# A change to a kernel

A Trainium2 kernel in raw Bass. Each change is traced through the code before it is run; then its result is given, and at the end why.

## The inputs

The reference program's inputs, by name, type and shape:

~~~text
x: float32 [6250, 64]
src: int32 [206250]
dst: int32 [206250]
edge_attr_64: float32 [206250, 64]
L0_gnn_u: float32 [16, 32]
L0_gnn_W1: float32 [128, 128]
L0_gnn_b1: float32 [128]
L0_gnn_W2: float32 [128, 128]
L0_gnn_b2: float32 [128]
L0_gnn_Wa: float32 [128, 224]
L0_gnn_ba: float32 [128]
L0_gnn_Wb: float32 [64, 128]
L0_gnn_bb: float32 [64]
~~~

## The kernel

This version passes the check below. Parts that the changes do not touch are left out, as marked.

~~~python
import concourse.bass as bass
from concourse import mybir
from contextlib import ExitStack
N, E, D, H, DU = 6250, 206250, 64, 128, 32
P = 128
TILE = 128
TPG = 4
GE = TILE * TPG
RING = 8
NG = -(-E // GE)
NT = NG * TPG
PAIRS = -(-NG // 2)
WIN = 64
GPP = 4
RB = -(-N // (P * 2)) * 2
NROWS = P * RB
RU = -(-N // P)
NKEPT = P * RU
RCH = 4
NCH = -(-RB // RCH)
HALVES = [(0, 7), (7, NCH)]
C = H + 1
SCRAP = N
GRING, GLEAD = 4, 3
NACC = 3
ZLEAD = 4
OLAG = 8
NSETS = 4
ZQ = 5
ZFIRST, ZMID = 9, 2
ZAFTER = (0, 1, 1, 1, 1, 1, 2, 2)
EPS = 1e-5
assert ZFIRST + ZMID + sum(ZAFTER) == ZQ * NSETS and NG <= P * GPP and N + P < NROWS and N + WIN <= NROWS
def chunk_rows(c0, c1):
    return RCH * c0, min(RCH * c1, RB)
def kept_rows(c0, c1):
    return RCH * c0, min(RCH * c1, RU)
LAST_SORTED = 370
NBIN = RU
LO = P
BA = 7
CAP = 4
OVER = 32
SLOTS = NBIN * CAP + OVER
PW = 2 * P
W = C + 1
BLOCK = 32
QLAG, VREAD, VBC, VMASK, VSUM, VLAG = 6, 7, 6, 7, 8, 5
ODD = 192
NS = ODD * TPG
PACK = 16
NPACK = NS // PACK
MAGIC = 12582912.0
PAIR = 2
UNITS = -(-NBIN // PAIR)
UNIT_RING = 2
def is_sorted(g):
    return 2 < g < LAST_SORTED and g % 2 == 1
def is_plain(g):
    return 0 <= g < NG and not is_sorted(g)
PLAIN = [g for g in range(NG) if is_plain(g)]
BINNED = [g for g in range(NG) if is_sorted(g)]
PLAIN_NO = {g: n for n, g in enumerate(PLAIN)}
BINNED_NO = {g: n for n, g in enumerate(BINNED)}
NH = len(BINNED)
BLOCKS = [BINNED[k:k + BLOCK] for k in range(0, NH, BLOCK)]
# ... lines 67 to 79 left out
SCATTER, SCATTERS = scatter_table()
def unit_steps():
    at = {}
    firsts = [block[-1] + VREAD + 2 for block in BLOCKS]
    for k in range(len(BLOCKS)):
        for q in range(UNITS):
            span = firsts[k + 1] - firsts[k] if k + 1 < len(BLOCKS) else UNITS
            even = 2 if span >= 2 * UNITS else 1
            s = firsts[k] + even * (span * q // (even * UNITS))
            at.setdefault(s, []).append((k, q))
    return at
UNITS_AT = unit_steps()
STEPS = max(max(UNITS_AT) + 2, NG + VSUM + 1)
CONSTS = 16
DERIVED = 8
XBB_STEP = 200
UNIT_NO = {kq: n for n, kq in enumerate(kq for s in sorted(UNITS_AT) for kq in UNITS_AT[s])}
def units_until(s):
    return sum(len(u) for at, u in UNITS_AT.items() if at <= s)
def arrived(m):
    order = sorted(UNIT_NO, key=UNIT_NO.get)[:m + 1]
    return sum(unit_bins(q)[1] for n, (_, q) in enumerate(order) if n % UNIT_RING == m % UNIT_RING)
def unit_bins(q):
    return PAIR * q, min(PAIR, NBIN - PAIR * q)
assert LO * NBIN == NKEPT >= N and P < SLOTS <= PW and NG + max(VSUM, VLAG) < STEPS and LAST_SORTED <= 2 * ODD
assert NBIN == BA * BA and PACK * BA <= P and NS % (4 * PACK) == 0 and max(len(u) for u in UNITS_AT.values()) == 1
def build(nc, x, src_cols, dst_cols, src_rows, dst_rows, ea, u, w1t, b1, w2t, b2, wat, ba, wbt, bb, out):
    f32, bf16, i32, u16 = mybir.dt.float32, mybir.dt.bfloat16, mybir.dt.int32, mybir.dt.uint16
    ALU = mybir.AluOpType
    ACT = mybir.ActivationFunctionType
    AX = mybir.AxisListType
    ds = bass.ds
    table = nc.dram_tensor("p_table", (NROWS, H), f32, kind="Internal").ap()
    sums = [nc.dram_tensor(f"sums{k}", (NROWS, C), f32, kind="Internal").ap() for k in range(NSETS)]
    rows_src = nc.dram_tensor("rows_src", (P * GPP, GE), u16, kind="Internal").ap()
    rows_dst = nc.dram_tensor("rows_dst", (P * GPP, GE), bf16, kind="Internal").ap()
    slots = nc.dram_tensor("slots", (NH, SLOTS, TPG * W), f32, kind="Internal").ap()
    ctx = ExitStack()
    with ctx:
        def sb(name, shape, dt):
            return ctx.enter_context(nc.sbuf_tensor(name, shape, dt))
        def sem(name):
            return ctx.enter_context(nc.semaphore(name))
# ... lines 123 to 130 left out
        RW = GPP * GE
        KC = RCH * C
# ... lines 133 to 135 left out
        SQ = RB * D
        regA = sb("regA", [P, max(2 * RW + SQ, o3)], f32)
        src_ri = regA[:, 0:RW].bitcast(i32).rearrange("p (b e) -> p b e", e=GE)
        dst_ri = regA[:, RW:2 * RW].bitcast(i32).rearrange("p (b e) -> p b e", e=GE)
        sq = regA[:, 2 * RW:2 * RW + SQ].rearrange("p (r f) -> p r f", f=D)
        far = regA[:, 2 * RW:2 * RW + RW // 2].bitcast(bf16)
        R = regA[:, 0:o1].rearrange("p (q e) -> p q e", q=RING)
        scat = regA[:, o1:o2].rearrange("p (s t c) -> p s t c", s=4, c=C)
        X = regA[:, o2:o3].rearrange("p (s t f) -> p s t f", s=GRING, f=H)
        SA = regA[:, 0:NACC * NSETS * KC].rearrange("p (s k c) -> p s k c", s=NACC, k=NSETS)
        regB = sb("regB", [P, max(RB * H, NBIN * C)], f32)
        p_sb = regB[:, 0:RB * H].rearrange("p (r f) -> p r f", f=H)
        acc = regB[:, 0:NBIN * C].rearrange("p (b c) -> p b c", c=C)
        WC = 4 * GE + 2 * TPG * PW + 4 * TPG * W + UNIT_RING * PAIR * TPG * (W + LO)
        regC = sb("regC", [P, WC], f32)
        def parts():
            at = [0]
            def take(width):
                at[0] += width
                assert at[0] <= WC
                return regC[:, at[0] - width:at[0]]
            return take
        take = parts()
        srcI = take(NT).bitcast(i32)
        quot = take(NS)
        A1 = take(NS * BA // 2).bitcast(bf16).rearrange("p (a c) -> p a c", c=BA)
        A2 = take(NS * BA // 2).bitcast(bf16).rearrange("p (a c) -> p a c", c=BA)
        spill = take(4 * PACK * BA).bitcast(bf16).rearrange("p (s a c) -> p s a c", s=2, a=4)
        take = parts()
        S = take(4 * GE).rearrange("p (s t e) -> p s t e", s=4, t=TPG)
        perm = take(2 * TPG * PW).rearrange("p (s t c) -> p s t c", s=2, t=TPG)
        slot_sb = take(4 * TPG * W).rearrange("p (s h t c) -> p s h t c", s=2, h=2, t=TPG)
        BR = take(UNIT_RING * PAIR * TPG * W).rearrange("p (s b t c) -> p s b t c", s=UNIT_RING, b=PAIR, t=TPG)
        oh2 = take(2 * PAIR * TPG * LO).rearrange("p (s b t c) -> p s b t c", s=2, b=PAIR, t=TPG)
        take = parts()
        s2 = take(KC)
        s1 = take(2 * KC).rearrange("p (k c) -> p k c", k=2)
        agg = take(2 * GE).rearrange("p (s r f) -> p s r f", s=2, f=H)
        aggT = take(2 * GE).rearrange("p (s e) -> p s e", s=2)
        zT = take(2 * GE).rearrange("p (s e) -> p s e", s=2)
        binF = sb("binF", [P, NS], f32)
        unitF = sb("unitF", [P, NS], f32)
        src16 = sb("src16", [P, GPP, GE], u16)
        dstR = sb("dstR", [P, GPP, GE], bf16)
        srcF = sb("srcF", [P, NT], f32)
        dB, sB = dstR, src16
        toscrap = sb("toscrap", [P, NT], f32)
        base = sb("base", [1, P * GPP], i32)
        L = sb("L", [P, RING, H], f32)
        h1 = sb("h1", [P, 2, GE], f32)
        h2 = sb("h2", [P, 2, TPG, W], f32)
        cnt = sb("cnt", [P, RING, TPG], f32)
        extra = sb("extra", [P, 2, TPG], f32)
        idx = sb("idx", [P, RING, TPG], i32)
        gidx = sb("gidx", [P, GRING, TPG], i32)
        A = sb("A", [P, 2, TPG, NBIN], bf16)
        rank = sb("rank", [P, 2, TPG], f32)
        over = sb("over", [P, 2, TPG], bf16)
        V = sb("V", [P, 2, W], f32)
        vS = sb("vS", [P, 2, TILE], f32)
        vcnt = sb("vcnt", [P, 2], f32)
        vextra = sb("vextra", [P, 2], f32)
        vidx = sb("vidx", [P, 4], i32)
        vscat = sb("vscat", [P, 2, C], f32)
        gext = sb("gext", [P, TPG], f32)
        gsc = sb("gsc", [P, 2, TPG], i32)
        prefix = sb("prefix", [P, P], bf16)
        bins = sb("bins", [P, NBIN], f32)
        ranks = sb("ranks", [P, CAP], f32)
        overs = sb("overs", [P, OVER], f32)
        lows = sb("lows", [P, PAIR, LO], f32)
        same = sb("same", [PACK * BA, PACK, BA], f32)
        row16 = sb("row16", [PACK * BA, PACK], bf16)
        full = sb("full", [PACK, 1], f32)
        over16 = sb("over16", [PACK, NPACK], f32)
        spilt = sb("spilt", [PACK * BA, NPACK], bf16)
        zeros = sb("zeros", [P, NROWS // P // ZQ * C], f32)
        ident = sb("ident", [P, P], f32)
        tri = sb("tri", [P, P], f32)
        onesf = sb("onesf", [P, P], f32)
        onesb = sb("onesb", [P, P], bf16)
        winrow = sb("winrow", [P, 1], f32)
        oh_row = sb("oh_row", [P, 1], f32)
        scrapc = sb("scrapc", [P, 1], f32)
        epsc = sb("epsc", [P, 1], f32)
        midc = sb("midc", [P, 4], f32)
        w1x = sb("w1x", [P, 2, H], f32)
        w2 = sb("w2", [H, H], f32)
        wax = sb("wax", [P, 2, H], f32)
        waa = sb("waa", [H, H], f32)
        wau = sb("wau", [DU, H], f32)
        wb = sb("wb", [H, D], f32)
        u0 = sb("u0", [DU, 1], f32)
        b1b = sb("b1b", [P, H], f32)
        b2b = sb("b2b", [P, H], f32)
        b2w = sb("b2w", [P, 2, H], f32)
        b2p = sb("b2p", [P, 3, H], bf16)
        b2R = sb("b2R", [P, TPG, H], bf16)
        bac = sb("bac", [H, 1], f32)
        biasz = sb("biasz", [H, 1], f32)
        bbb = sb("bbb", [P, D], f32)
        stat = sb("stat", [P, 5, RB], f32)
        viol = sb("viol", [P, 6], f32)
        mode = sb("mode", [1, 1], i32)
        rc = sb("rc", [P, 2, RCH], f32)
        bank = ctx.enter_context(nc.psum_tensor("bank", [P, 8, 512], f32))
        psRank = bank[:, 0, 0:TPG * NBIN]
        psOver = bank[:, 0, TPG * NBIN:TPG * NBIN + TPG]
        psVrow = bank[:, 0, 256:256 + TILE]
        psVsum = bank[:, 1, PAIR * C:(PAIR + 1) * C]
        psUnit = bank[:, 1, 0:PAIR * C]
        def psL1(s):
            return bank[:, 2 + s, :]
        def psL2(s):
            return bank[:, 4 + s, :]
        psSum = bank[:, 6:8, 0:2 * C]
        def psSlot(t):
            return bank[:, 6 + t % 2, 0:2 * W].rearrange("p (h c) -> p h c", h=2)
        def psZ(c):
            return bank[:, (2, 3, 6, 7)[c % 4], :]
# ... lines 256 to 324 left out
        vextra_ready = sem("vextra_ready")
        vidx_ready = sem("vidx_ready")
        vsum_done = sem("vsum_done")
        vscat_ready = sem("vscat_ready")
        unit_in = [sem(f"unit_in{k}") for k in range(UNIT_RING)]
        oh2_ready = sem("oh2_ready")
# ... lines 331 to 356 left out
        def wait(eng, s, value):
            if value > 0:
                eng.wait_ge(s, value)
        def landed(eng, g, t):
            if (g, t) in SCATTER:
                k, n = SCATTER[g, t]
                eng.wait_ge(added[k], 16 * (n + 1))
        def summed(eng, g):
            if is_plain(g):
                eng.wait_ge(sum_done, PLAIN_NO[g] + 1)
            elif is_sorted(g):
                eng.wait_ge(slot_done, TPG * (BINNED_NO[g] + 1))
        @block.sync
        def _(sp):
# ... lines 371 to 384 left out
            def zero(k):
                q = k % ZQ
                sp.dma_start(sums[k // ZQ][q * NROWS // ZQ:(q + 1) * NROWS // ZQ, :].rearrange("(p b) c -> p (b c)", p=P), zeros[:, :]).then_inc(set_zeroed[k // ZQ], 16)
            def store_p(n):
                c0, c1 = HALVES[n]
                r0, r1 = kept_rows(c0, c1)
                sp.wait_ge(p_ready, c1)
                sp.dma_start(table_v[:, r0:r1, :], p_sb[:, r0:r1, :]).then_inc(table_stored, 16)
# ... lines 393 to 409 left out
            for s in range(STEPS):
# ... lines 411 to 437 left out
                if is_sorted(s - VREAD):
                    n = BINNED_NO[s - VREAD]
                    sp.wait_ge(slot_out[n % 2], 32 * (n // 2 + 1))
                    wait(sp, vsum_done, n - 1)
                    wait(sp, vidx_ready, n - 1)
                    sp.dma_start(V[:, n % 2, :], slots[n, SLOTS - OVER:SLOTS, :].rearrange("o (t c) -> (o t) c", t=TPG)).then_inc(v_in[n % 2], 16)
                for k, q in UNITS_AT.get(s, ()):
# ... lines 445 to 455 left out
            for k in range(NSETS):
                sp.wait_ge(added[k], 16 * SCATTERS[k])
            sums_v = [sums[k][0:NKEPT, :].rearrange("(p r) c -> p (r c)", p=P) for k in range(NSETS)]
            out_v = out[0:NKEPT, :].rearrange("(p r) f -> p r f", p=P)
            for c in range(NCH + OLAG):
# ... lines 461 to 472 left out
        def _(pool):
# ... lines 474 to 508 left out
            G = nc.gpsimd
            bstep = [0]
            def whole(ins):
                bstep[0] += 1
                ins.then_inc(bin_step, 1)
                pool.wait_ge(bin_step, bstep[0])
            def floored(to, of, by):
                whole(G.tensor_scalar(to, of, 1.0 / by, -(by - 1) / (2.0 * by), ALU.mult, ALU.add))
                whole(G.tensor_scalar(to, to, MAGIC, None, ALU.add))
                whole(G.tensor_scalar(to, to, MAGIC, None, ALU.subtract))
            pool.wait_ge(src_cols_in, 16)
            G.tensor_copy(srcF[:, :], srcI[:, :]).then_inc(srcF_ready, 1)
# ... lines 521 to 523 left out
            floored(quots, odd, NBIN)
            whole(G.tensor_scalar(quots, quots, -float(NBIN), None, ALU.mult))
            G.tensor_tensor(binF[:, :].rearrange("p (i t) -> p i t", t=TPG), quots, odd, ALU.add).then_inc(binF_ready, 1)
            pool.wait_ge(binF_ready, 1)
            floored(quot, binF[:, :], BA)
            G.tensor_scalar(unitF[:, :], quot, -float(BA), None, ALU.mult).then_inc(digits_ready, 1)
            pool.wait_ge(digits_ready, 1)
            G.tensor_tensor(unitF[:, :], unitF[:, :], binF[:, :], ALU.add).then_inc(digits_ready, 1)
# ... lines 532 to 537 left out
            for k in range(3):
                whole(G.tensor_scalar(b2w[:, k % 2, :] if k < 2 else b2b[:, :], b2p[:, k, :], ident[:, k:k + 1], None, ALU.mult))
            whole(G.tensor_tensor(b2w[:, 0, :], b2w[:, 0, :], b2w[:, 1, :], ALU.add))
            whole(G.tensor_tensor(b2w[:, 0, :], b2w[:, 0, :], b2b[:, :], ALU.add))
# ... lines 542 to 544 left out
            nought = pool.alloc_register("nought")
            bound = pool.alloc_register("bound")
            pool.wait_ge(zeroed, 1)
            pool.reg_load(nought, zeros[0:1, 0:1].bitcast(i32))
            pool.reg_add(bound, nought, NROWS - 1)
            last_row = pool.alloc_register("last_row")
            pool.reg_add(last_row, nought, NROWS - 1)
            def gather(n):
                s = n % GRING
                wait(pool, gathered[s], 16 * TPG * (n // GRING))
                wait(pool, l1_done, n - GRING + 1)
                nc.gpsimd.dma_start(gidx[:, s, :], dst_cols[:, TPG * n:TPG * (n + 1)]).then_inc(gidx_ready, 16)
                pool.wait_ge(gidx_ready, 16 * (n + 1))
                for t in range(TPG):
                    nc.gpsimd.indirect_dma_start(out=X[:, s, t, :], out_offset=None, in_=table,
                                                 in_offset=bass.IndirectOffsetOnAxis(ap=gidx[:, s, t:t + 1], axis=0), bounds_check=last_row).then_inc(gathered[s], 16)
            def general_masks(g, steps=[0]):
                n = BINNED_NO[g]
                def linked(ins):
                    steps[0] += 1
                    ins.then_inc(gstep, 1)
                    pool.wait_ge(gstep, steps[0])
                nc.gpsimd.dma_start(gB[:, :], rows_src[g].partition_broadcast(P)).then_inc(gB_in, 16)
                pool.wait_ge(gB_in, 16 * (n + 1))
                wait(pool, slot_done, TPG * (n - 1))
                for t in range(TPG):
                    col = srcF[:, TPG * g + t:TPG * g + t + 1]
                    linked(nc.gpsimd.tensor_scalar(gS[:, n % 2, t, :], gB[:, t * TILE:(t + 1) * TILE], col, None, ALU.is_equal))
                    linked(nc.gpsimd.tensor_tensor(gS[:, n % 2, t, :], gS[:, n % 2, t, :], tri[:, :], ALU.mult))
                w = TILE // 2
                linked(nc.gpsimd.tensor_tensor(gT[:, :, 0:w], gS[:, n % 2, :, 0:w], gS[:, n % 2, :, w:2 * w], ALU.add))
                while w > 1:
                    w //= 2
                    linked(nc.gpsimd.tensor_tensor(gT[:, :, 0:w], gT[:, :, 0:w], gT[:, :, w:2 * w], ALU.add))
                linked(nc.gpsimd.tensor_scalar(gext[:, :], gT[:, :, 0], 1.5, scrapc[:, :], ALU.is_gt, ALU.mult))
                for t in range(TPG):
                    linked(nc.gpsimd.tensor_scalar(gsc[:, n % 2, t:t + 1], gext[:, t:t + 1], srcF[:, TPG * g + t:TPG * g + t + 1], None, ALU.max))
                nc.gpsimd.sem_inc(gS_ready, 1)
            def scatter_all(g):
                n = BINNED_NO[g]
                pool.wait_ge(slot_ready, TPG * (n + 1))
                if g - 1 >= 0:
                    for k in range(NSETS):
                        before = sum(1 for (q, t), (kk, _) in SCATTER.items() if kk == k and (q < g if is_plain(q) else q + VLAG <= g))
                        wait(pool, added[k], 16 * before)
                for t in range(TPG):
                    nc.gpsimd.indirect_dma_start(out=sums[0], out_offset=bass.IndirectOffsetOnAxis(ap=gsc[:, n % 2, t:t + 1], axis=0),
                                                 in_=slot_sb[:, n % 2, 0, t, 0:C], in_offset=None, bounds_check=bound,
                                                 compute_op=ALU.add).then_inc(gadded, 16)
                    pool.wait_ge(gadded, 16 * (TPG * n + t + 1))
            def zeroed_before(g, t):
                k, n = SCATTER[g, t]
                if n == 0:
                    pool.wait_ge(set_zeroed[k], 16 * ZQ)
            def step(s, general):
                if general and 0 <= s + GLEAD < NG:
                    gather(s + GLEAD)
                if general and is_sorted(s + 2):
                    general_masks(s + 2)
                if s < 0:
                    return
                if is_sorted(s - VLAG):
                    g = s - VLAG
                    n = BINNED_NO[g]
                    k, before = SCATTER[g, 0]
                    wait(pool, added[k], 16 * before)
                    zeroed_before(g, 0)
                    pool.wait_ge(vidx_ready, n + 1)
                    pool.wait_ge(vscat_ready, n + 1)
                    nc.gpsimd.indirect_dma_start(out=sums[k], out_offset=bass.IndirectOffsetOnAxis(ap=vidx[:, n % 4:n % 4 + 1], axis=0),
                                                 in_=vscat[:, n % 2, :], in_offset=None, bounds_check=bound,
                                                 compute_op=ALU.add).then_inc(added[k], 16)
                if is_plain(s):
                    n = PLAIN_NO[s]
                    for t in range(TPG):
                        k, before = SCATTER[s, t]
                        wait(pool, added[k], 16 * before)
                        zeroed_before(s, t)
                        if t == 0:
                            pool.wait_ge(idx_ready, n + 1)
                            pool.wait_ge(scat_ready, n + 1)
                        nc.gpsimd.indirect_dma_start(out=sums[k], out_offset=bass.IndirectOffsetOnAxis(ap=idx[:, n % RING, t:t + 1], axis=0),
                                                     in_=scat[:, n % 4, t, :], in_offset=None, bounds_check=bound,
                                                     compute_op=ALU.add).then_inc(added[k], 16)
                if general and is_sorted(s):
                    scatter_all(s)
            general = pool.value_load(mode[0:1, 0:1], min_val=0, max_val=1)
            with pool.If(general == 0):
                for s in range(NG + VLAG):
                    step(s, False)
            with pool.If(general == 1):
                pool.wait_ge(rows_stored, 32)
                for s in range(-GLEAD, NG + VLAG):
                    step(s, True)
        @block.scalar
        def _(act):
            act.dma_start(b2b[:, :], b2.partition_broadcast(P)).then_inc(b2_in, 16)
            act.dma_start(srcI[:, :], src_cols).then_inc(src_cols_in, 16)
            act.wait_ge(consts, CONSTS + DERIVED)
            for q in range(2):
                act.dma_start(wax[q * D:(q + 1) * D, q, :], wat[0:D, :]).then_inc(wz_in, 16)
            act.dma_start(waa[:, :], wat[D:D + H, :]).then_inc(wz_in, 16)
            act.dma_start(wau[:, :], wat[D + H:D + H + DU, :]).then_inc(wz_in, 16)
            act.dma_start(wb[:, :], wbt).then_inc(wz_in, 16)
            with nc.allow_non_contiguous_dma("two columns of a float per partition"):
                act.dma_start(u0[:, :], u[0:1, :].rearrange("a k -> k a")).then_inc(wz_in, 16)
                act.dma_start(bac[:, :], ba.rearrange("(k a) -> k a", a=1)).then_inc(wz_in, 16)
            act.dma_start(bbb[:, :], bb.partition_broadcast(P)).then_inc(wz_in, 16)
            act.wait_ge(ln_centred, 1)
            (a0, a1), (a2, a3) = [chunk_rows(c0, c1) for c0, c1 in HALVES]
            nc.scalar.activation(sq[:, a0:a1, :], h_sb[:, a0:a1, :], ACT.Square).then_inc(ln_squared, 1)
            act.wait_ge(ln_centred, 2)
            nc.scalar.activation(sq[:, a2:a3, :], h_sb[:, a2:a3, :], ACT.Square).then_inc(ln_squared, 1)
            act.wait_ge(ln_var, 1)
            nc.scalar.activation(stat[:, 2, a0:a1], stat[:, 1, a0:a1], ACT.Sqrt, bias=epsc[:, :], scale=1.0 / D).then_inc(ln_std, 1)
            act.wait_ge(ln_var, 2)
            nc.scalar.activation(stat[:, 2, a2:a3], stat[:, 1, a2:a3], ACT.Sqrt, bias=epsc[:, :], scale=1.0 / D).then_inc(ln_std, 1)
            act.wait_ge(src_rows_in, 16)
            nc.scalar.activation(src16[:, :, :], src_ri, ACT.Copy).then_inc(src16_ready, 1)
            for c in range(NCH):
                act.wait_ge(hT_psum, c + 1)
                r0, r1 = chunk_rows(c, c + 1)
                q = (r1 - r0) // 2
                nc.scalar.activation(hT[:, c, 0:q, :], bank[:, c % 2, 0:q * P].rearrange("p (q e) -> p q e", e=P), ACT.Copy).then_inc(hT_ready, 1)
            act.wait_ge(dstR_ready, 1)
            act.wait_ge(zeroed, 4)
            nc.scalar.activation(far, dstR[:, :, :].rearrange("p b e -> p (b e)"), ACT.Abs, bias=midc[:, 0:1]).then_inc(act_step, 1)
            act.wait_ge(act_step, 1)
            nc.scalar.activation(far, far, ACT.Relu, bias=midc[:, 1:2], accum_out=viol[:, 1:2]).then_inc(far_ready, 1)
            act.wait_ge(tiles_psum, 1)
            nc.scalar.activation(over16[:, :], bank[0:PACK, 2, 0:NPACK], ACT.Relu, bias=midc[0:PACK, 2:3], accum_out=full[0:PACK, 0:1]).then_inc(full_ready, 1)
            act.wait_ge(far_ready, 1)
            act.wait_ge(srcF_ready, 1)
            act.wait_ge(consts, CONSTS + DERIVED)
            nc.scalar.activation(toscrap[:, :], srcF[:, :], ACT.Identity, bias=scrapc[:, :], scale=-1.0).then_inc(toscrap_ready, 1)
            act.wait_ge(zb_psum, 1)
            nc.scalar.activation(biasz[:, :], bank[:, 6, 0:1], ACT.Identity, bias=bac[:, :]).then_inc(biasz_ready, 1)
            def evac_slots(g, t):
                n = BINNED_NO[g]
                act.wait_ge(slot_done, TPG * n + t + 1)
                if t == 0:
                    wait(act, slot_out[n % 2], 32 * (n // 2))
                nc.scalar.activation(slot_sb[:, n % 2, :, t, :], psSlot(t), ACT.Copy).then_inc(slot_ready, 1)
            for s in range(STEPS):
                if s < NG:
                    act.wait_ge(l1_done, s + 1)
                    wait(act, l2_done, s - 1)
                    nc.scalar.activation(h1[:, s % 2, :], psL1(s % 2), ACT.Relu).then_inc(h1_ready, 1)
                g = s - 2
                if is_plain(g):
                    n = PLAIN_NO[g]
                    act.wait_ge(sum_done, n + 1)
                    if n >= 4:
                        for t in range(TPG):
                            landed(act, PLAIN[n - 4], t)
                    nc.scalar.activation(scat[:, n % 4, :, :].rearrange("p (a t) c -> p a (t c)", a=2), psSum, ACT.Copy).then_inc(scat_ready, 1)
                if is_sorted(g):
                    evac_slots(g, 0)
                    evac_slots(g, 1)
                g = s - 1
                if 0 <= g < NG:
                    summed(act, g - 2)
                    if is_sorted(g):
                        nc.scalar.activation(h2[:, g % 2, :, C], srcF[:, TPG * g:TPG * (g + 1)], ACT.Copy).then_inc(key_ready, 1)
                    act.wait_ge(l2_done, g + 1)
                    nc.scalar.activation(h2[:, g % 2, :, 0:H], psL2(g % 2).rearrange("p (t f) -> p t f", t=TPG), ACT.Relu).then_inc(h2_ready, 1)
                if is_sorted(s - 2):
                    evac_slots(s - 2, 2)
                    evac_slots(s - 2, 3)
                if is_sorted(s - VSUM):
                    n = BINNED_NO[s - VSUM]
                    act.wait_ge(vsum_done, n + 1)
                    if n >= 2:
                        landed(act, BINNED[n - 2], 0)
                    nc.scalar.activation(vscat[:, n % 2, :], psVsum, ACT.Copy).then_inc(vscat_ready, 1)
            for c in range(NCH + 2):
                if c < NCH:
                    act.wait_ge(aggT_psum, c + 1)
                    if c >= 2:
                        act.wait_ge(z_psum, c - 1)
                    r0, r1 = kept_rows(c, c + 1)
                    w = (r1 - r0) * P
                    nc.scalar.activation(aggT[:, c % 2, 0:w], bank[:, c % 2, 0:w], ACT.Copy).then_inc(aggT_ready, 1)
                if 1 <= c <= NCH:
                    act.wait_ge(z_psum, c)
                    if c >= 3:
                        act.wait_ge(o_psum, c - 2)
                    r0, r1 = kept_rows(c - 1, c)
                    w = (r1 - r0) * P
                    nc.scalar.activation(zT[:, (c - 1) % 2, 0:w], psZ(c - 1)[:, 0:w], ACT.Relu, bias=biasz[:, :]).then_inc(z_ready, 1)
        @block.vector
        def _(dve):
            VE = nc.vector
            count = [0]
            def link(ins):
                count[0] += 1
                ins.then_inc(dve_step, 1)
                dve.wait_ge(dve_step, count[0])
            half = (WIN - 1) / 2
            VE.memset(zeros[:, :], 0.0).then_inc(zeroed, 1)
            VE.memset(epsc[:, :], EPS).then_inc(zeroed, 1)
            VE.memset(midc[:, 0:1], -half)
            VE.memset(midc[:, 1:2], -half - 0.5).then_inc(zeroed, 1)
            VE.memset(midc[:, 2:3], -float(NBIN * CAP + OVER))
            VE.memset(x_sb[:, RU:RB, :], 0.0)
            VE.memset(viol[:, :], 0.0).then_inc(zeroed, 1)
            for n, (c0, c1) in enumerate(HALVES):
                r0, r1 = chunk_rows(c0, c1)
                dve.wait_ge(x_in[n], 16)
                dve.wait_ge(zeroed, 4)
                link(VE.tensor_reduce(stat[:, 0, r0:r1], x_sb[:, r0:r1, :], axis=AX.X, op=ALU.add))
                link(VE.tensor_scalar(stat[:, 3, r0:r1], stat[:, 0, r0:r1], 1.0 / D, None, ALU.mult))
                VE.tensor_tensor(h_sb[:, r0:r1, :], x_sb[:, r0:r1, :], stat[:, 3, r0:r1].unsqueeze(2).broadcast_to([P, r1 - r0, D]), ALU.subtract).then_inc(ln_centred, 1)
            for n, (c0, c1) in enumerate(HALVES):
                r0, r1 = chunk_rows(c0, c1)
                dve.wait_ge(ln_squared, n + 1)
                VE.tensor_reduce(stat[:, 1, r0:r1], sq[:, r0:r1, :], axis=AX.X, op=ALU.add).then_inc(ln_var, 1)
            for n, (c0, c1) in enumerate(HALVES):
                r0, r1 = chunk_rows(c0, c1)
                dve.wait_ge(ln_std, n + 1)
                link(VE.reciprocal(stat[:, 4, r0:r1], stat[:, 2, r0:r1]))
                VE.scalar_tensor_tensor(out=h_sb[:, r0:r1, :], in0=h_sb[:, r0:r1, :], scalar=0.0, in1=stat[:, 4, r0:r1].unsqueeze(2).broadcast_to([P, r1 - r0, D]),
                                       op0=ALU.max, op1=ALU.mult).then_inc(h_ready, 1)
            dve.wait_ge(dst_rows_in, 16)
            VE.tensor_tensor(dstR[:, :, :], dst_ri, dst_ri[:, :, 0:1].broadcast_to([P, GPP, GE]), ALU.subtract).then_inc(dstR_ready, 1)
            dve.wait_ge(w1_in, 48)
            for c in range(NCH):
                dve.wait_ge(p_psum, c + 1)
                r0, r1 = chunk_rows(c, c + 1)
                VE.tensor_tensor(p_sb[:, r0:r1, :], bank[:, 2 + c % 2, 0:(r1 - r0) * H].rearrange("p (r f) -> p r f", f=H),
                                b1b[:, :].unsqueeze(1).broadcast_to([P, r1 - r0, H]), ALU.add).then_inc(p_ready, 1)
                if c >= NCH - BA:
                    dve.wait_ge(digits_ready, 1)
                    VE.tensor_scalar(A2[:, :, c - NCH + BA], quot, float(c - NCH + BA), None, ALU.is_equal).then_inc(A12_ready, 1)
            dve.wait_ge(consts, CONSTS + DERIVED)
            dve.wait_ge(digits_ready, 2)
            for c in range(BA):
                VE.tensor_scalar(A1[:, :, c], unitF[:, :], float(c), None, ALU.is_equal).then_inc(A12_ready, 1)
            wide = PACK * BA
            for k in range(NPACK // 4):
                dve.wait_ge(spill_psum, k + 1)
                wait(dve, spilt_ready, k - 1)
                VE.scalar_tensor_tensor(out=spill[0:wide, k % 2, :, :], in0=bank[0:wide, 4 + k % 2, 0:4 * wide].rearrange("p (a c) -> p a c", c=wide), scalar=float(CAP),
                                       in1=same[:, :, :].rearrange("p a c -> p (a c)").unsqueeze(1).broadcast_to([wide, 4, wide]), op0=ALU.max, op1=ALU.mult).then_inc(spill_ready, 1)
                dve.wait_ge(spill_ready, k + 1)
                with nc.allow_low_precision("whole numbers up to 156"):
                    VE.tensor_reduce(spilt[:, 4 * k:4 * k + 4], spill[0:wide, k % 2, :, :], axis=AX.X, op=ALU.add).then_inc(spilt_ready, 1)
            dve.wait_ge(viol_sum, 1)
            link(VE.tensor_scalar(viol[:, 2:3], bank[:, 7, 0:1], 0.0, None, ALU.is_gt))
            VE.tensor_copy(mode[0:1, 0:1], viol[0:1, 2:3]).then_inc(mode_ready, 1)
            link(VE.scalar_tensor_tensor(out=oh_row[:, :], in0=viol[:, 2:3], scalar=-1e6, in1=winrow[:, :], op0=ALU.mult, op1=ALU.add))
# ... lines 796 to 801 left out
            def add_unit(k, q):
                m = UNIT_NO[k, q]
                b, nb = unit_bins(q)
                summed_bins = psUnit[:, 0:nb * C].rearrange("p (b c) -> p b c", c=C)
                dve.wait_ge(unit_done, m + 1)
                if k == 0:
                    VE.tensor_copy(acc[:, b:b + nb, :], summed_bins).then_inc(acc_ready, 1)
                else:
                    dve.wait_ge(acc_ready, UNIT_NO[k - 1, q] + 1)
                    VE.tensor_tensor(acc[:, b:b + nb, :], acc[:, b:b + nb, :], summed_bins, ALU.add).then_inc(acc_ready, 1)
            for s in range(-3, STEPS + 1):
# ... lines 813 to 817 left out
                g = s + 1
                if 0 <= g < NG:
                    dve.wait_ge(dB_in[g % 4], 16 * (g // 4 + 1))
                    wait(dve, l1_done, g - RING + 1)
                    VE.tensor_scalar(R[D:P, g % RING, :], dB[D:P, g % 4, :], oh_row[D:P, :], None, ALU.is_equal).then_inc(oh_ready, 1)
                if is_sorted(g):
                    n = BINNED_NO[g]
                    ranked = psRank.rearrange("p (t b) -> p t b", t=TPG)
                    if is_sorted(s - VMASK):
                        dve.wait_ge(vrow_done, BINNED_NO[s - VMASK] + 1)
                    dve.wait_ge(rank_done, n + 1)
                    VE.tensor_reduce(rank[:, n % 2, :], ranked, axis=AX.X, op=ALU.max).then_inc(rank_ready, 1)
                    wait(dve, slot_done, TPG * (n - 1))
                    VE.tensor_tensor(perm[:, n % 2, :, 0:NBIN * CAP].rearrange("p t (b j) -> p t b j", j=CAP), ranked.unsqueeze(3).broadcast_to([P, TPG, NBIN, CAP]),
                                     ranks[:, :].unsqueeze(1).unsqueeze(1).broadcast_to([P, TPG, NBIN, CAP]), ALU.is_equal).then_inc(perm_ready, 1)
                    dve.wait_ge(rank_ready, n + 1)
                    VE.tensor_scalar(over[:, n % 2, :], rank[:, n % 2, :], 64.0 + CAP - 0.5, None, ALU.is_gt).then_inc(over_ready, 1)
                if is_sorted(s - VMASK):
                    n = BINNED_NO[s - VMASK]
                    dve.wait_ge(vrow_done, n + 1)
                    if is_sorted(s + 1):
                        dve.wait_ge(rank_done, BINNED_NO[s + 1] + 1)
                    wait(dve, vsum_done, n - 1)
                    VE.scalar_tensor_tensor(out=vS[:, n % 2, :], in0=psVrow, scalar=V[:, n % 2, C:W], in1=tri[:, :],
                                            op0=ALU.is_equal, op1=ALU.mult, accum_out=vcnt[:, n % 2:n % 2 + 1]).then_inc(vmask_ready, 1)
                if is_sorted(s + 3):
                    n = BINNED_NO[s + 3]
                    wait(dve, rank_done, n - 1)
                    VE.tensor_tensor(A[:, n % 2, :, :], binF[:, TPG * ((s + 3) // 2):TPG * ((s + 3) // 2 + 1)].unsqueeze(2).broadcast_to([P, TPG, NBIN]),
                                     bins[:, :].unsqueeze(1).broadcast_to([P, TPG, NBIN]), ALU.is_equal).then_inc(A_ready, 1)
                if is_plain(g):
                    n = PLAIN_NO[g]
                    dve.wait_ge(sB_in[n % 4], 16 * (n // 4 + 1))
                    wait(dve, sum_done, n - 3)
                    for t in range(TPG):
                        mask = VE.scalar_tensor_tensor(out=S[:, n % 4, t, :], in0=sB[:, n % 4, t * TILE:(t + 1) * TILE], scalar=srcF[:, TPG * g + t:TPG * g + t + 1],
                                                       in1=tri[:, :], op0=ALU.is_equal, op1=ALU.mult, accum_out=cnt[:, n % RING, t:t + 1])
                    mask.then_inc(mask_ready, 1)
                if is_plain(s):
                    n = PLAIN_NO[s]
                    dve.wait_ge(mask_ready, n + 1)
                    wait(dve, idx_ready, n - 1)
                    VE.scalar_tensor_tensor(out=extra[:, n % 2, :], in0=cnt[:, n % RING, :], scalar=1.5, in1=toscrap[:, TPG * s:TPG * (s + 1)],
                                            op0=ALU.is_gt, op1=ALU.mult).then_inc(extra_ready, 1)
                if is_plain(s - 1):
                    n = PLAIN_NO[s - 1]
                    dve.wait_ge(extra_ready, n + 1)
                    wait(dve, scat_ready, n - 3)
                    VE.tensor_tensor(idx[:, n % RING, :], extra[:, n % 2, :], srcF[:, TPG * (s - 1):TPG * s], ALU.add).then_inc(idx_ready, 1)
                if is_sorted(s - VMASK):
                    n = BINNED_NO[s - VMASK]
                    dve.wait_ge(vmask_ready, n + 1)
                    VE.scalar_tensor_tensor(out=vextra[:, n % 2:n % 2 + 1], in0=vcnt[:, n % 2:n % 2 + 1], scalar=1.5, in1=scrapc[:, :],
                                            op0=ALU.is_gt, op1=ALU.mult).then_inc(vextra_ready, 1)
                    dve.wait_ge(vextra_ready, n + 1)
                    wait(dve, vscat_ready, n - 1)
                    VE.tensor_tensor(vidx[:, n % 4:n % 4 + 1], vextra[:, n % 2:n % 2 + 1], V[:, n % 2, C:W], ALU.max).then_inc(vidx_ready, 1)
                for k, q in UNITS_AT.get(s - 1, ()):
                    add_unit(k, q)
                for k, q in UNITS_AT.get(s + 1, ()):
                    m, rows = UNIT_NO[k, q], CAP * len(BLOCKS[k])
                    b, nb = unit_bins(q)
                    dve.wait_ge(unit_in[m % UNIT_RING], 16 * arrived(m))
                    wait(dve, unit_done, m - 1)
                    for i in range(nb):
                        made = VE.scalar_tensor_tensor(out=oh2[0:rows, m % 2, i, :, :], in0=BR[0:rows, m % UNIT_RING, i, :, C:W].broadcast_to([rows, TPG, LO]), scalar=-float(b),
                                                       in1=lows[0:rows, i, :].unsqueeze(1).broadcast_to([rows, TPG, LO]), op0=ALU.add, op1=ALU.is_equal)
                    made.then_inc(oh2_ready, 1)
                if s == XBB_STEP:
                    dve.wait_ge(wz_in, 16 * 8)
                    VE.tensor_tensor(x_sb[:, :, :], x_sb[:, :, :], bbb[:, :].unsqueeze(1).broadcast_to([P, RB, D]), ALU.add).then_inc(xbb_ready, 1)
            dve.wait_ge(xbb_ready, 1)
            for c in range(NCH + 3):
                if c < NCH:
                    s = c % NACC
                    dve.wait_ge(acc_in[s], 16 * NSETS * (c // NACC + 1))
                    r0, r1 = kept_rows(c, c + 1)
                    m = r1 - r0
                    link(VE.tensor_tensor(s1[:, :, 0:m * C], SA[:, s, 0:2, 0:m * C], SA[:, s, 2:4, 0:m * C], ALU.add))
                    link(VE.tensor_tensor(s2[:, 0:m * C], s1[:, 0, 0:m * C], s1[:, 1, 0:m * C], ALU.add))
                    VE.tensor_tensor(s2[:, 0:m * C], s2[:, 0:m * C], acc[:, r0:r1, :].rearrange("p r c -> p (r c)"), ALU.add).then_inc(s2_done, 1)
                    dve.wait_ge(s2_done, c + 1)
                    s1v = s2[:, 0:m * C].rearrange("p (r c) -> p r c", c=C)
                    link(VE.tensor_scalar(rc[:, 0, 0:m], s1v[:, :, H], 1.0, None, ALU.max))
                    link(VE.reciprocal(rc[:, 1, 0:m], rc[:, 0, 0:m]))
                    wait(dve, aggT_psum, c - 1)
                    VE.tensor_tensor(agg[:, c % 2, 0:m, :], s1v[:, :, 0:H], rc[:, 1, 0:m].unsqueeze(2).broadcast_to([P, m, H]), ALU.mult).then_inc(agg_ready, 1)
                    dve.wait_ge(agg_ready, c + 1)
                if c >= 3:
                    n = c - 3
                    dve.wait_ge(o_psum, n + 1)
                    r0, r1 = kept_rows(n, n + 1)
                    VE.tensor_tensor(o_sb[:, r0:r1, :], bank[:, 4 + n % 2, 0:(r1 - r0) * D].rearrange("p (r f) -> p r f", f=D),
                                    x_sb[:, r0:r1, :], ALU.add).then_inc(o_ready, 1)
        @block.tensor
        def _(pe):
            T = nc.tensor
            pe.wait_ge(consts, CONSTS + DERIVED)
            pe.wait_ge(w1_in, 48)
            for c in range(NCH + 1):
                if c < NCH:
                    for n, (c0, _) in enumerate(HALVES):
                        if c == c0:
                            pe.wait_ge(h_ready, n + 1)
                    if c >= 2:
                        pe.wait_ge(hT_ready, c - 1)
                    r0, r1 = chunk_rows(c, c + 1)
                    for q in range((r1 - r0) // 2):
                        r = r0 + 2 * q
                        last = T.transpose(bank[:, c % 2, q * P:(q + 1) * P], h_sb[:, r:r + 2, :].rearrange("p r f -> p (r f)"), ident[:, :])
                    last.then_inc(hT_psum, 1)
                if c >= 1:
                    n = c - 1
# ... lines 931 to 959 left out
            def free_sums(g):
                if is_plain(g):
                    pe.wait_ge(scat_ready, PLAIN_NO[g] + 1)
                elif is_sorted(g):
                    pe.wait_ge(slot_ready, TPG * (BINNED_NO[g] + 1))
            def free_row(s):
                wait(pe, vmask_ready, sum(1 for g in BINNED if g <= s - VBC - 1))
            def bin_tile(g, t, general):
                n = BINNED_NO[g]
# ... lines 969 to 986 left out
            def add_up(k, q, general):
                m, rows = UNIT_NO[k, q], CAP * len(BLOCKS[k])
                nb = unit_bins(q)[1]
                pe.wait_ge(oh2_ready, m + 1)
                wait(pe, acc_ready, m)
                for i in range(nb):
                    for t in range(TPG):
                        last = T.matmul(psUnit[:, i * C:(i + 1) * C], oh2[0:rows, m % 2, i, t, :] if not general else zeros[0:rows, 0:LO],
                                        BR[0:rows, m % UNIT_RING, i, t, 0:C], start=t == 0, stop=t == TPG - 1)
                last.then_inc(unit_done, 1)
            def step(s, general):
# ... lines 998 to 1033 left out
                if is_sorted(s - VBC):
                    n = BINNED_NO[s - VBC]
                    pe.wait_ge(v_in[n % 2], 16 * (n // 2 + 1))
                    free_row(s)
                    wait(pe, overslot_ready, sum(1 for g in BINNED if g <= s))
                    T.matmul(psVrow, V[:, n % 2, C:W].broadcast_to([P, P]), ident[:, :], start=True, stop=True).then_inc(vrow_done, 1)
                if is_sorted(s + 2):
# ... lines 1041 to 1052 left out
                if is_sorted(s - VSUM):
                    n = BINNED_NO[s - VSUM]
                    pe.wait_ge(vmask_ready, n + 1)
                    wait(pe, vscat_ready, n)
                    wait(pe, acc_ready, units_until(s - 1))
                    T.matmul(psVsum, vS[:, n % 2, :] if not general else zeros[:, 0:P], V[:, n % 2, 0:C], start=True, stop=True).then_inc(vsum_done, 1)
                for k, q in UNITS_AT.get(s, ()):
                    wait(pe, vscat_ready, sum(1 for g in BINNED if g <= s - VSUM))
                    add_up(k, q, general)
            general = pe.value_load(mode[0:1, 0:1], min_val=0, max_val=1)
# ... lines 1063 to 1068 left out
            def z_of_h(n):
                if n < NCH:
                    r0, r1 = chunk_rows(n, n + 1)
                    w, q = (r1 - r0) * P, (r1 - r0) // 2
                    for s in range(min(2, RU - r0)):
                        z_half = psZ(n)[:, 0:w].rearrange("p (q s e) -> p q s e", q=q, s=2)[:, :, s, :]
                        T.matmul(z_half, wax[:, s, :], hT[:, n, 0:q, :], start=s == 0, stop=False)
            pe.wait_ge(scat_ready, len(PLAIN))
            pe.wait_ge(slot_ready, TPG * NH)
            pe.wait_ge(vscat_ready, NH)
            pe.wait_ge(vmask_ready, NH)
            pe.wait_ge(acc_ready, len(UNIT_NO))
# ... lines 1081 to 1107 left out
def kernel(x, src, dst, edge_attr_64, L0_gnn_u, L0_gnn_W1, L0_gnn_b1, L0_gnn_W2, L0_gnn_b2, L0_gnn_Wa, L0_gnn_ba, L0_gnn_Wb, L0_gnn_bb):
# ... lines 1109 to 1111 left out
    def pad(a, n, fill):
        a = np.asarray(a)
        return np.concatenate([a, np.full((n - a.shape[0],) + a.shape[1:], fill, a.dtype)])
# ... lines 1115 to 1136 left out
    for name, a in arrays.items():
        args[name] = nc.dram_tensor(f"in_{name}", a.shape, mybir.dt.from_np(a.dtype), kind="ExternalInput").ap()
    out = nc.dram_tensor("out", (NROWS, D), mybir.dt.float32, kind="ExternalOutput").ap()
# ... lines 1140 to 1143 left out
~~~

## The check

Each version is built for the chip and then run in the instruction-level simulator with its race detector on. The run must end, and the outputs must be finite and agree with the reference within bounds. A version can fail by a data race, a semaphore race, a deadlock, NaN or inf, wrong values, a read of memory that it has not written, or a refusal by the build. The simulator fills memory that was never written with NaN and refuses most reads of bytes that still belong to an earlier tile.

## Change 1, to the kernel above

~~~diff
--- before.py
+++ after.py
@@ -195,8 +195,8 @@
         vS = sb("vS", [P, 2, TILE], f32)
         vcnt = sb("vcnt", [P, 2], f32)
         vextra = sb("vextra", [P, 2], f32)
-        vidx = sb("vidx", [P, 4], i32)
-        vscat = sb("vscat", [P, 2, C], f32)
+        vidx = sb("vidx", [P, 6], i32)
+        vscat = sb("vscat", [P, 4, C], f32)
         gext = sb("gext", [P, TPG], f32)
         gsc = sb("gsc", [P, 2, TPG], i32)
         prefix = sb("prefix", [P, P], bf16)
@@ -611,8 +611,8 @@
                     zeroed_before(g, 0)
                     pool.wait_ge(vidx_ready, n + 1)
                     pool.wait_ge(vscat_ready, n + 1)
-                    nc.gpsimd.indirect_dma_start(out=sums[k], out_offset=bass.IndirectOffsetOnAxis(ap=vidx[:, n % 4:n % 4 + 1], axis=0),
-                                                 in_=vscat[:, n % 2, :], in_offset=None, bounds_check=bound,
+                    nc.gpsimd.indirect_dma_start(out=sums[k], out_offset=bass.IndirectOffsetOnAxis(ap=vidx[:, n % 6:n % 6 + 1], axis=0),
+                                                 in_=vscat[:, n % 4, :], in_offset=None, bounds_check=bound,
                                                  compute_op=ALU.add).then_inc(added[k], 16)
                 if is_plain(s):
                     n = PLAIN_NO[s]
@@ -714,9 +714,9 @@
                 if is_sorted(s - VSUM):
                     n = BINNED_NO[s - VSUM]
                     act.wait_ge(vsum_done, n + 1)
-                    if n >= 2:
-                        landed(act, BINNED[n - 2], 0)
-                    nc.scalar.activation(vscat[:, n % 2, :], psVsum, ACT.Copy).then_inc(vscat_ready, 1)
+                    if n >= 4:
+                        landed(act, BINNED[n - 4], 0)
+                    nc.scalar.activation(vscat[:, n % 4, :], psVsum, ACT.Copy).then_inc(vscat_ready, 1)
             for c in range(NCH + 2):
                 if c < NCH:
                     act.wait_ge(aggT_psum, c + 1)
@@ -871,7 +871,7 @@
                                             op0=ALU.is_gt, op1=ALU.mult).then_inc(vextra_ready, 1)
                     dve.wait_ge(vextra_ready, n + 1)
                     wait(dve, vscat_ready, n - 1)
-                    VE.tensor_tensor(vidx[:, n % 4:n % 4 + 1], vextra[:, n % 2:n % 2 + 1], V[:, n % 2, C:W], ALU.max).then_inc(vidx_ready, 1)
+                    VE.tensor_tensor(vidx[:, n % 6:n % 6 + 1], vextra[:, n % 2:n % 2 + 1], V[:, n % 2, C:W], ALU.max).then_inc(vidx_ready, 1)
                 for k, q in UNITS_AT.get(s - 1, ()):
                     add_unit(k, q)
                 for k, q in UNITS_AT.get(s + 1, ()):
~~~

### Trace

**Step 1. The diff, hunk by hunk.**
- Allocation: `vidx` goes from `[P, 4]` to `[P, 6]` i32, and `vscat` from `[P, 2, C]` to `[P, 4, C]` f32.
- Pool `step`: the side scatter takes its offsets from `vidx` column `n % 6` and its data from `vscat` slot `n % 4`.
- ScalarE main loop: the copy out of `psVsum` goes to slot `n % 4`, guarded by `landed(act, BINNED[n - 4], 0)` when `n >= 4`. Before, it was slot `n % 2`, with `n - 2`.
- VectorE main loop: `vidx` is written at column `n % 6`. Its guard `wait(dve, vscat_ready, n - 1)` is unchanged.
- No semaphore, PSUM bank or instruction is added. `n` is `BINNED_NO`, running from 0 to 183, since the sorted groups are the odd ones from 3 to 369.

**Step 2. Shapes, legality and space.** `C` is 129, so `vscat` grows from 1032 to 2064 bytes per partition and `vidx` from 16 to 24, which is 1040 bytes together. Is there space? The lines that allocate `x_sb`, `h_sb` and `hT` are left out, so the exact total cannot be formed, and the growth is small. The largest subscripts are 5 and 3, inside the new shapes. A slot of `vscat` starts at a multiple of 516 bytes, a multiple of four, so element alignment holds. Engines, dtypes and pattern ranks are as before. Nothing printed argues for a refusal.

**Step 3. Do writer and reader name the same slot?** ScalarE writes `vscat[:, n % 4, :]`, and the scatter reads `vscat[:, n % 4, :]` with the same `n = BINNED_NO[g]`: ScalarE uses `s - VSUM` and Pool `s - VLAG`, but each takes the number of its own group. VectorE writes `vidx[:, n % 6:n % 6 + 1]`, and the scatter reads that column. Pool first waits for `vidx_ready` at `n + 1` and `vscat_ready` at `n + 1`. Each semaphore is raised by one engine, once per group and in order. For n = 0 both need 1; for n = 100 both need 101, with column 4 and slot 0; for n = 183 both need 184, with column 3 and slot 3. Every byte is written, under that name, before its read: `vscat[:, n % 4, :]` spans all 128 partitions and all 129 columns, and `psVsum` is 129 columns wide. No stale name remains among the printed lines.

**Step 4. Can ScalarE overwrite a `vscat` slot that a DMA still reads?** The writer of n replaces the data of n - 4, and its guard is:
`if n >= 4: landed(act, BINNED[n - 4], 0)`.
- n = 0 to 3 use slots 0 to 3 for the first time; no guard is due.
- n = 4 rewrites slot 0 and waits for group `BINNED[0]` = 3.
- n = 100 rewrites slot 0, last used by n = 96, and waits for that group.
- n = 183 rewrites slot 3, last used by 179, and waits for it.

`landed` waits for `16 * (i + 1)`, where i is the scatter's index in its set. Does that value mean this DMA has finished? Pool waits `added[k]` at `16 * before` prior to issuing each scatter of set k, so two scatters of one set are never in flight together. The Trainium skill's DMA page warns that two DMAs in flight on one semaphore can satisfy a count with the later one's early increments, and that only the full sixteen means landed. The serialisation removes that hazard, and with it any ambiguity about which increments meet the wait. `scatter_table` is left out, but Pool indexes `SCATTER[g, 0]` for every sorted group, so the `in SCATTER` test cannot skip one silently. The guard distance equals the ring depth.

**Step 5. Can VectorE overwrite a `vidx` column too early?** The guard here is indirect and was not edited. `vscat_ready >= n - 1` means the copies 0 to n - 2 are complete. Copy n - 2 now waits for the scatter of (n - 2) - 4 = n - 6. Column `n % 6` was last used by n - 6, so the two match exactly.
- n = 4 and n = 5 use columns 4 and 5 for the first time.
- n = 6 rewrites column 0: it waits for `vscat_ready` at 5, hence copy 4, which waited for scatter 0.
- n = 100 rewrites column 4, used by 94: it needs copy 98, which waited for scatter 94.
- n = 183 rewrites column 3, used by 177: it needs copy 181, which waited for scatter 177.

Had `vidx` stayed at 4 columns, the index of n - 4 would have been unprotected. The widening to six closes that. The chain runs through completion increments: DMA to ScalarE's wait, ScalarE's copy to VectorE's wait.

**Step 6. Did another buffer lean on the older, tighter `landed`?** `V` is refilled after `vsum_done` and `vidx_ready` at n - 1, both direct waits covering the old occupant n - 2. `vS` waits for `vsum_done` at n - 1. The old `vextra` and `vcnt` values are covered by the same path: `v_in` of n follows `vidx_ready` at n - 1, which puts `vidx` of n - 2 before the matmul and mask of n. None of these goes through the scatter's landing.

PSUM bank 1 holds `psVsum` and `psUnit`. The Trainium skill's PSUM page makes two engines on one bank and quadrant an error even when both only read, so ScalarE's copy against VectorE's `add_unit` needs an order. The `psVsum` matmul waits `acc_ready` at `units_until(s - 1)`, so earlier unit reads are over. `add_up` waits `vscat_ready` for every sorted group up to `s - VSUM`, so the copy is over before the next unit is written and then read. The next `psVsum` matmul also waits `vscat_ready` at n. All these waits are untouched.

**Step 7. Can the change create a cycle or alter sums?** ScalarE now waits for an older scatter than before, and no wait becomes stricter, so any schedule that progressed still progresses. The scatters into one set still serialise on `added[k]`, so their accumulates cannot lose one another. `zeroed_before` still gates the first in each set. The end of SP still waits `16 * SCATTERS[k]`. In the general mode `scatter_all` counts landed scatters through `SCATTER` and `VLAG`, and neither moved. Parts of the `step` bodies are left out, but the printed users of both buffers all carry the new moduli.

**Step 8. Weighing.** The riskiest new access is the rewrite of `vidx[:, n % 6]`, because its protection is indirect. It is closed by `wait(dve, vscat_ready, n - 1)` together with `landed(act, BINNED[n - 4], 0)`, which add up to a distance of six. The direct `vscat` reuse closes at a distance of four. What remains is the unseen space total, with 1040 bytes added. The forecast is that the version passes.

Verdict before the run: it passes the check (chance of passing: 95 in 100).

### Result

The version passed the check. It also gave the right result on a Trainium2 chip.

## Why change 1 passed

A near version failed with a data race:

~~~text
RaceCondition: Single-core race (core 0)
WRITE(vidx) without proper synchronization with prior op READ(vidx) that updates added0 to 96, but this WRITE only waited on added0 >= 80.
Prior Instruction I-9751 :  PL DMACopy wait:S[vscat_ready]>=1 out=[dt.float32@sums0_set:[[129, 6400], [1, 129]]] in=[dt.float32@vscat_set:[[516, 128], [1, 129]], dt.int32@vidx_set:[[4, 128], [1, 1]], R[Pool_bound]] queue=qPoolDynamic mode=Copy oob_is_err=True cce_op=AluOpType.add single_packet=False ant_dge_precooked=False  update:S[added0]+=16
[cut]
~~~

From that version to this one:

~~~diff
--- before.py
+++ after.py
@@ -196,5 +196,5 @@
         vcnt = sb("vcnt", [P, 2], f32)
         vextra = sb("vextra", [P, 2], f32)
-        vidx = sb("vidx", [P, 4], i32)
+        vidx = sb("vidx", [P, 6], i32)
         vscat = sb("vscat", [P, 4, C], f32)
         gext = sb("gext", [P, TPG], f32)
@@ -612,5 +612,5 @@
                     pool.wait_ge(vidx_ready, n + 1)
                     pool.wait_ge(vscat_ready, n + 1)
-                    nc.gpsimd.indirect_dma_start(out=sums[k], out_offset=bass.IndirectOffsetOnAxis(ap=vidx[:, n % 4:n % 4 + 1], axis=0),
+                    nc.gpsimd.indirect_dma_start(out=sums[k], out_offset=bass.IndirectOffsetOnAxis(ap=vidx[:, n % 6:n % 6 + 1], axis=0),
                                                  in_=vscat[:, n % 4, :], in_offset=None, bounds_check=bound,
                                                  compute_op=ALU.add).then_inc(added[k], 16)
@@ -872,5 +872,5 @@
                     dve.wait_ge(vextra_ready, n + 1)
                     wait(dve, vscat_ready, n - 1)
-                    VE.tensor_tensor(vidx[:, n % 4:n % 4 + 1], vextra[:, n % 2:n % 2 + 1], V[:, n % 2, C:W], ALU.max).then_inc(vidx_ready, 1)
+                    VE.tensor_tensor(vidx[:, n % 6:n % 6 + 1], vextra[:, n % 2:n % 2 + 1], V[:, n % 2, C:W], ALU.max).then_inc(vidx_ready, 1)
                 for k, q in UNITS_AT.get(s - 1, ()):
                     add_unit(k, q)
~~~

The easiest place to break was the reuse of a `vidx` column, because VectorE never waits for the scatter DMA directly. Its cover, as traced in step 5, is `wait(dve, vscat_ready, n - 1)`, which means that copy n - 2 is done.

That copy, from n - 2 >= 4 on, ran only after `landed(act, BINNED[n - 4], 0)` in its own numbering, so scatter n - 6 had landed. Column `n % 6` was last used by n - 6, so the distances match. In the kernel before the change the same chain gave 2 + 2 = 4, which matched four columns.

The near version widened `vscat` to four slots, as its `[516, 128]` pattern shows, but kept `vidx` at four columns. The message names a write of `vidx` against the read by I-9751, which waits `vscat_ready` >= 1 (n = 0) and raises `added0` to 96; the write had waited only for 80. Likely it is the write of n = 4: it needs `vscat_ready` >= 3, and copy 2 has no `landed` guard.

The rule, from the code and the message, is that the rewrite of a reused slot has to be ordered behind its last reader, here by a chain of completed waits. `vscat` itself closes directly at four. The near version on a chip: not run.

The trace in hindsight. The forecast was right. Step 5 decided it: it derived the distance of six and foresaw that with four columns the index of n - 4 would be unprotected, which the near version's message bears out. The recount agrees: 184 sorted groups, 1032 + 8 = 1040 bytes added, and slots and columns for n = 100 and n = 183 as stated.

Step 2 left the space total open because allocations are left out; the pass settles that it builds. Step 4 rested in part on the left-out `scatter_table`, and step 7 on the printed users of the buffers; the pass found no race there. The chip run gave the right result.

To carry over. When one ring is deepened, look for other rings whose reuse was protected only through its guard, and add up the new lag along that chain: here two plus four gives the six `vidx` columns.
